# A change to a kernel

A Trainium2 kernel in raw Bass. Each change is traced through the code before it is run; then its result is given, and at the end why.

## The inputs

The reference program's inputs, by name, type and shape:

~~~text
x: float32 [8, 256, 512]
ctx_2048: float32 [8, 256, 512]
L0_xattn_Wq: float32 [512, 512]
L0_xattn_Wk: float32 [128, 512]
L0_xattn_Wv: float32 [128, 512]
L0_xattn_Wfc: float32 [512, 512]
L0_xattn_bfc: float32 [512]
L0_ffn_gate_weight: float32 [8, 512]
L0_ffn_gate_w: float32 [8, 352, 512]
L0_ffn_up_w: float32 [8, 352, 512]
L0_ffn_down_w: float32 [8, 512, 352]
L0_ffn_sh_gate_w: float32 [704, 512]
L0_ffn_sh_up_w: float32 [704, 512]
L0_ffn_sh_down_w: float32 [512, 704]
~~~

## The kernel

This version passes the check below. Parts that the changes do not touch are left out, as marked.

~~~python
from contextlib import ExitStack
import concourse.bass as bass
from concourse import mybir
F32 = mybir.dt.float32
BF16 = mybir.dt.bfloat16
I32 = mybir.dt.int32
F16 = mybir.dt.float16
ALU = mybir.AluOpType
ACT = mybir.ActivationFunctionType
AX = mybir.AxisListType
P = 128
D = 512
KD = D // P
BATCH, SEQ = 8, 256
T = BATCH * SEQ
TILES = T // P
HEADS, GROUPS, HD = 32, 8, 16
# ... lines 18 to 20 left out
NE, F = 8, 352
SH = 2
FT = [(0, 128), (128, 128), (256, 96)]
GU_W = KD * 2 * F
HALF = GU_W // 2
CUTS = 2 * (NE + SH)
X_SCALE = 1024.0
TOP_EXP = 14
NF = len(FT)
FP = NF * P
DN_W = NF * D
ROOT_BITS = float(0x5F3759DF + (15 << 23))
SLOTS = 2 * T // P + NE - 1
BLOCKS, BT = 4, 512
TPB = BT // P
# ... lines 36 to 41 left out
MG, HH, UB = 2, 2, BT // SEQ
UG = MG * UB
# ... lines 44 to 46 left out
Q_BANKS = ((1, 2, 3, 4),) * 3 + ((2, 3, 4, 2),)
ONE = 2.0 ** 15
Q_CUT = 2.0 ** -20
K_TOP = 11
FILLS = 4
VW = 32
FREE = 16
HELD = 5
# ... lines 55 to 60 stand in the diff
        return nc.dram_tensor(name, shape, dt, kind="Internal").ap()
    q_parts = dram("q_parts", (2, KD, BLOCKS, P, BT), F16)
    k_parts = dram("k_parts", (2, BLOCKS, P, BT), F16)
# ... lines 64 to 74 left out
    with ExitStack() as ctx:
        def sb(name, shape, dt=F32):
            return ctx.enter_context(nc.sbuf_tensor("sb_" + name, shape, dt))
        def sem(name):
            return ctx.enter_context(nc.semaphore(name))
        psum = ctx.enter_context(nc.psum_tensor("psum", [P, 8 * 512], F32))
        bank = [psum[:, i * 512:(i + 1) * 512] for i in range(8)]
        weights = sb("weights", [P, (NE + SH) * (GU_W + DN_W)])
        GU0, DN0 = 0, NE * GU_W
        SHGU0 = NE * (GU_W + DN_W)
        SHDN0 = SHGU0 + SH * GU_W
        def words(at, n):
            return weights[:, at:at + n]
# ... lines 88 to 90 left out
        RING = (0, 1, 2, 3, 4, 0, 1, 3, 2, 0)
# ... lines 92 to 105 left out
        at = 0
# ... lines 107 to 114 left out
        at = DN0 + (NE - HELD) * DN_W
# ... lines 116 to 126 left out
        at = P1_0
        wq_sb = words(at, KD * D).rearrange("p (k n) -> p k n", k=KD)
        at += KD * D
        wkv_sb = words(at, KD * 2 * P).rearrange("p (k n) -> p k n", k=KD)
        at += KD * 2 * P
        wq_words = words(at, KD * D)
        wq16 = wq_words.bitcast(F16).rearrange("p (s k n) -> p s k n", s=2, k=KD)
        at += KD * D
        parts = [words(at + s * BT, BT).bitcast(F16).rearrange("p (s t) -> p s t", s=2) for s in range(3)]
# ... lines 136 to 152 stand in the diff
        assert at == SHGU0
        rows = sb("rows", [P, 8 * D])
        def row(i):
            return rows[:, i * D:(i + 1) * D]
        ident = sb("ident", [P, P])
# ... lines 158 to 161 left out
        gw_sb = sb("gw_sb", [P, KD, NE])
        zero_row = sb("zero_row", [P, D])
# ... lines 164 to 172 stand in the diff
        h_sum = sb("h_sum", [P, 2])
# ... lines 174 to 185 stand in the diff
        stats = sb("stats", [P, TPB, 6])
# ... lines 187 to 196 left out
        def small(at, n):
            return rows[:, 3 * D + at:3 * D + at + n]
        mx = [small(s * NM, NM) for s in range(2)]
        o_rec = small(2 * NM, TPB * HPG).rearrange("p (a h) -> p a h", a=TPB)
        kq_max, kq_top = small(80, 5), small(96, 5)
        kq_all = [small(88 + s, 1)[0:1] for s in range(2)]
        kq_exp, kq_scale_i, kq_inv_i = small(104, 5).bitcast(I32), small(112, 5).bitcast(I32), small(120, 5).bitcast(I32)
        kq_scale, kq_inv, exp_scale = small(112, 5), small(120, 5), small(128, BLOCKS)
        kq_row = [small(136 + s * P, P)[0:1] for s in range(2)]
        mvs = [mv[:], small(400, 2 * TPB).rearrange("p (a c) -> p a c", c=2)]
# ... lines 207 to 213 stand in the diff
        res_in, x2_sb, xn2_sb = [row(0), row(1)], [row(2), row(3)], [row(4), row(5)]
        lnT = [row(6), row(7)]
        xb_sb = lnT
        ln16 = [zero_row[:].bitcast(F16), ln16_sb[:].bitcast(F16)]
# ... lines 218 to 235 left out
        logits, score, pos = route[:, 0], route[:, 1], route[:, 2]
# ... lines 237 to 255 left out
        slot_tok = sb("slot_tok", [P, SLOTS], I32)
        reverse = sb("reverse", [P, NE])
        lane_i = grank[:].rearrange("p t g -> p (t g)")[:, 0:2 * TILES].bitcast(I32)
        slot_lane = gmax[:].rearrange("p t g -> p (t g)")[:, 0:2 * TILES]
        slot_block = gmax[:].rearrange("p t g -> p (t g)")[:, 2 * TILES:4 * TILES]
        lane_hot = rows[:, 4 * D:8 * D].bitcast(F16).rearrange("p (n l) -> p n l", l=P)
        block_tok = [a.bitcast(F16)[:, 0:TILES * SLOTS].rearrange("p (t m) -> p t m", m=SLOTS)
# ... lines 263 to 269 stand in the diff
        h_raw, h_square, h_factor, h_rooted = sem("h_raw"), sem("h_square"), sem("h_factor"), sem("h_rooted")
# ... lines 271 to 275 left out
        x_ld = [sem(f"x_ld{s}") for s in range(3)]
# ... lines 277 to 280 left out
        kq_ready, v_ready, v_free = sem("kq_ready"), sem("v_ready"), sem("v_free")
        part1, rest_done = sem("part1"), sem("rest_done")
        xT_high, ln_scales, ln_pool = sem("xT_high"), sem("ln_scales"), sem("ln_pool")
        wq_square, wq_high, wq_low = sem("wq_square"), sem("wq_high"), sem("wq_low")
# ... lines 285 to 290 stand in the diff
        ot_ready = sem("ot_ready")
# ... lines 292 to 296 left out
        a_ld, A_SEEN = (kq_t, kq_all_done, kq_row_done, kq_tt), BLOCKS + 1
        r_ld = [sem(f"r_ld{s}") for s in range(2)]
        ota_ready, ota_evac, fc_ready, xb_done = sem("ota_ready"), sem("ota_evac"), sem("fc_ready"), sem("xb_done")
        xb_ld = [sem(f"xb_ld{s}") for s in range(2)]
        xb_st = [sem(f"xb_st{s}") for s in range(2)]
        x2_done, ln2_factors, ln2_done = sem("x2_done"), sem("ln2_factors"), sem("ln2_done")
        lnt_ready, lnt_evac, gate_ready, gate_evac = sem("lnt_ready"), sem("lnt_evac"), sem("gate_ready"), sem("gate_evac")
# ... lines 304 to 307 left out
        half_max_done, w_max_done, w_max_t, w_max_b0, w_max_b, w_max_tt, scale_done = (
            sem("half_max_done"), sem("w_max_done"), sem("w_max_t"), sem("w_max_b0"), sem("w_max_b"), sem("w_max_tt"), sem("scale_done"))
        gu_ld = [sem(f"gu_ld{s}") for s in range(3)]
        gu_first, gu_scaled, gu_cut, gu_cut_v = sem("gu_first"), sem("gu_scaled"), sem("gu_cut"), sem("gu_cut_v")
        ln16_done, xt_first, x_cut_high = sem("ln16_done"), sem("xt_first"), sem("x_cut_high")
        soft_in, soft_exp, sel_done, pre_ready, slots_done, offs_done = (
            sem("soft_in"), sem("soft_exp"), sem("sel_done"), sem("pre_ready"), sem("slots_done"), sem("offs_done"))
# ... lines 315 to 321 stand in the diff
        g_ready, u_ready, sil_done = sem("g_ready"), sem("u_ready"), sem("sil_done")
# ... lines 323 to 326 left out
        lx_ld, LX_SEEN = c_ld, (16, 32)
# ... lines 328 to 334 stand in the diff
        last_hT = [bank[6 + a].bitcast(F16)[:, 0:FP].rearrange("p (j t) -> p j t", j=NF) for a in range(2)]
        XT_BANK, FIRST_ROWS = 7, 4
        TOTAL = PA + PB + PC
        def early_done(m):
# ... lines 339 to 344 stand in the diff
        @block.sync
        def _(sp):
# ... lines 347 to 356 left out
            def load_x_block(n):
                if n >= 3:
                    sp.wait_ge(xT_ready, TPB * (n - 2))
                sp.dma_start(x_in[n % 3], x_blocks[n]).then_inc(x_ld[n % 3], 16)
# ... lines 361 to 379 left out
                sp.dma_start(dst.rearrange("s p t -> p s t"), parts[par]).then_inc(parts_st[par], 16)
# ... lines 381 to 386 stand in the diff
            def load_down(e):
                if e < NE - 1:
                    sp.dma_start(dn_raw(e + 1), wdn[e]).then_inc(dn_ld_late if e in (5, 6) else dn_ld, 16)
                else:
                    for j, to in enumerate((zero_row, ln16_sb, dn_tail)):
                        sp.dma_start(to[:], wdn[e, :, j * D:(j + 1) * D]).then_inc(dn_ld_last, 16)
# ... lines 393 to 405 left out
            for n in range(BLOCKS):
                if n + 2 < BLOCKS:
# ... lines 408 to 410 left out
                for l in range(KQ):
# ... lines 412 to 417 stand in the diff
                                sp.wait_ge(parts_st[b], FREE + 16 * len(range(b, KQ, 3)))
                            sp.wait_ge(kones, 2 * 4)
                        load_unit(0, first_units[n, l])
            for b in range(3):
                sp.wait_ge(parts_st[b], FREE + 16 * len(range(b, BLOCKS * KQ, 3)))
            sp.wait_ge(kq_ready, KQ * BLOCKS)
# ... lines 424 to 428 left out
            def store_attn(u):
                sp.wait_ge(attn_done, UG * (u + 1))
                n, m = u // KD, u % KD
# ... lines 432 to 438 stand in the diff
                sp.wait_ge(st_ready, u * UG * FILLS)
# ... lines 440 to 445 left out
            def load_res_rows(b, s):
                sp.dma_start(res_in[s], xb_dram[bass.ds(b * 2 + s, 1)].rearrange("o p d -> (o p) d")).then_inc(r_ld[s], 16)
# ... lines 448 to 635 left out
        def _(pool):
# ... lines 637 to 641 left out
            nc.gpsimd.memset(zero_row[:], 0.0).then_inc(consts, 1)
# ... lines 643 to 658 left out
            pool.wait_ge(v_ones, 2 * BLOCKS)
# ... lines 660 to 664 left out
            for n in range(2, BLOCKS):
                pool.wait_ge(ln_scales, n - 1)
# ... lines 667 to 672 stand in the diff
                nc.gpsimd.dma_start(stage_p2[c % 2], wgu[h // 2, :, h % 2 * HALF:(h % 2 + 1) * HALF]).then_inc(gu_ld[c % 2], 16)
            def load_held(h):
                nc.gpsimd.dma_start(stage_p3[h % 3], wgu[h // 2, :, h % 2 * HALF:(h % 2 + 1) * HALF]).then_inc(gu_ld[h % 3], 16)
            def scaled_weights(c):
                return stage_p2[c % 2] if c < CUTS_P2 else stage_p3[(c - CUTS_P2) % 3], w_scale[:, cut_order[c] // 2:cut_order[c] // 2 + 1]
            def scale_weights(c):
                stage, scale = scaled_weights(c)
                pool.wait_ge(gu_first, c + 1)
                nc.gpsimd.tensor_tensor(stage, stage, scale.broadcast_to([P, HALF]), ALU.mult).then_inc(gu_scaled, 1)
            def pool_cuts(c):
                return c + 1 if c < CUTS_P2 else CUTS_P2 + (c - CUTS_P2) // 2 + 1
            def second_part(c):
# ... lines 685 to 687 left out
                nc.gpsimd.tensor_tensor(low, stage, high, ALU.subtract).then_inc(gu_cut, 1)
                pool.wait_ge(gu_cut, pool_cuts(c))
            def cut_weights(c):
                stage, scale = scaled_weights(c)
                high, _ = cut_place(cut_order[c])
                pool.wait_ge(gu_ld[c % 2], 16 * (c // 2 + 1))
                nc.gpsimd.tensor_tensor(high, stage, scale.broadcast_to([P, HALF]), ALU.mult).then_inc(gu_first, 1)
# ... lines 695 to 698 left out
            pool.wait_ge(kq_ready, KQ * BLOCKS)
            pool.wait_ge(scale_done, 1)
            for b in range(3):
                pool.wait_ge(parts_st[b], FREE + 16 * len(range(b, BLOCKS * KQ, 3)))
# ... lines 703 to 709 left out
            def add_bias(i):
                pool.wait_ge(xb_ld[i % 2], i // 2 * 16 + 16)
                nc.gpsimd.tensor_tensor(xb_sb[i % 2], xb_sb[i % 2], bfc_sb, ALU.add).then_inc(xb_done, 1)
# ... lines 713 to 721 stand in the diff
                if t + 1 < TILES:
                    load_x(t + 1)
                add_bias(t)
            def dn_second(e, count, pieces):
                pool.wait_ge(dn_high, count)
                n = DN_W // len(pieces)
# ... lines 728 to 731 left out
                for j, raw in enumerate(pieces):
                    part = nc.gpsimd.tensor_tensor(dn_place(e, 1)[:, j * n:(j + 1) * n], raw,
                                                   dn_place(e, 0)[:, j * n:(j + 1) * n], ALU.subtract)
                part.then_inc(dn_cut, 1)
            pool.wait_ge(attn_done, UNITS * UG)
# ... lines 737 to 744 stand in the diff
                else:
                    pool.wait_ge(gu_cut_v, h // 2 + 1)
# ... lines 747 to 753 stand in the diff
            nc.gpsimd.iota(tok_id, [[P, TILES]], base=0, channel_multiplier=1,
                           allow_small_or_imprecise_dtypes=True).then_inc(iotas, 1)
            def gather_slot(m):
                if m >= 2:
                    pool.wait_ge(xt_ready, m - 1)
                nc.gpsimd.indirect_dma_start(
                    out=slot_in[m % 2], out_offset=None, in_=xn2_rows,
                    in_offset=bass.IndirectOffsetOnAxis(ap=slot_tok[:, m:m + 1], axis=0)).then_inc(slot_ld[m % 2], 16)
# ... lines 762 to 768 left out
            for q in range(2 * EARLY):
# ... lines 770 to 774 left out
                for to, idx in ((gather_1[q], p1_i), (gather_2[q], p2_i)):
                    nc.gpsimd.indirect_dma_start(
                        out=to, out_offset=None, in_=slot_y,
                        in_offset=bass.IndirectOffsetOnAxis(ap=idx[:, t:t + 1], axis=0)).then_inc(gat_ld[q % 4], 16)
        @block.scalar
        def _(act):
            act.dma_start(x_in[0], x_blocks[0]).then_inc(x_ld[0], 16)
# ... lines 782 to 784 left out
            def cut_first(n, l):
# ... lines 786 to 790 left out
                nc.scalar.activation(parts[par][:, 0, :], bank[Q_BANKS[n][l - 1] if l else 0], ACT.Copy,
                                     scale=(kq_scale[:, n:n + 1] if l == 0 else Q_CUT)).then_inc(part1, 1)
# ... lines 793 to 795 left out
            def square_half(h):
                act.wait_ge(max_ld[h % 4], 16 * (h // 4 + 1))
                nc.scalar.activation(max_stage[h % 4], max_stage[h % 4], ACT.Square,
                                     accum_out=half_max[:, h:h + 1]).then_inc(half_max_done, 1)
# ... lines 800 to 804 left out
            def xT_first(n, a):
                act.wait_ge(xT_ready, n * TPB + a + 1)
                nc.scalar.activation(xnT[n % 2][:, 0, :, a * P:(a + 1) * P],
                                     bank[XT_BANKS[a]].rearrange("p (k t) -> p k t", k=KD), ACT.Copy,
                                     scale=X_SCALE).then_inc(xT_high, 1)
            def wq_first(m):
                cols = slice(m * P, (m + 1) * P)
                nc.scalar.activation(wq16[:, 0, :, cols], wq_sb[:, :, cols], ACT.Copy,
                                     scale=kq_scale[:, WQ:WQ + 1]).then_inc(wq_high, 1)
            def v_out(n):
# ... lines 815 to 821 stand in the diff
                act.wait_ge(wq_ld[s], 16)
                nc.scalar.activation(wq_words[:, 2 * s * D:2 * (s + 1) * D], wq_sb[:, 2 * s:2 * s + 2, :].rearrange("p k n -> p (k n)"),
                                     ACT.Square, accum_out=wq_squares[:, s:s + 1]).then_inc(wq_squared, 1)
            SQUARES = ((1, 1, 1, 1, 1), (2, 2, 0, 1, 0), (2, 1, 1, 1, 0), (2, 1, 1, 1, 0))
            h = 0
            for n in range(BLOCKS):
# ... lines 828 to 840 left out
                if n == BLOCKS - 1:
                    neg_max_rows(0, 0, 0)
# ... lines 843 to 848 stand in the diff
                    cut_first(n, l)
# ... lines 850 to 852 left out
                    if n == 1 and l == 2:
                        std_block(3)
                        nc.scalar.activation(warm, ident[:, 0:TPB], ACT.Exp)
            def attn_out(G):
# ... lines 857 to 859 left out
                nc.scalar.copy(o_raw[G % 4], bank[6][:, 0:SEQ]).then_inc(pv_evac, 1)
            exp_by = [nc.scalar.alloc_register(f"exp_by{n}") for n in range(BLOCKS)]
            act.wait_ge(rest_done, KQ * BLOCKS + 1)
            for n in range(BLOCKS):
                nc.scalar.reg_load(exp_by[n], exp_scale[0:1, n:n + 1].bitcast(I32))
            for G in range(UNITS * UG):
                n = G // (UG * KD)
                for f in range(FILLS):
# ... lines 868 to 871 left out
                    nc.scalar.activation(probs[G % 2][:, kt, pair * 512:(pair + 1) * 512], bank[4 + f % 2], ACT.Exp,
                                         scale=exp_by[n]).then_inc(exp_done, 1)
                if G > 0:
# ... lines 875 to 889 stand in the diff
            def ln2_out(t, s):
                act.wait_ge(ln2_factors, t + 1)
                act.wait_ge(xn2_stored[s], t // 2 * 16 + FREE)
                nc.scalar.activation(xn2_sb[s], x2_sb[s], ACT.Identity, scale=rstd[:, s:s + 1],
# ... lines 894 to 896 left out
            attn_out(UNITS * UG - 1)
# ... lines 898 to 903 stand in the diff
                for j, raw in enumerate(pieces):
                    n = DN_W // len(pieces)
                    part = nc.scalar.activation(dn_place(e, 0)[:, j * n:(j + 1) * n], raw, ACT.Copy, scale=dn_scale[:, e:e + 1])
                part.then_inc(dn_high, 1)
            def first_part(h):
                act.wait_ge(gu_ld[h % 3], (16 * CUTS_P2 // 2 if h % 3 < 2 else 0) + h // 3 * 16 + 16)
                nc.scalar.activation(cut_place(h)[0], stage_p3[h % 3], ACT.Copy,
                                     scale=w_scale[:, h // 2:h // 2 + 1]).then_inc(gu_first, 1)
            for t in range(2, TILES):
# ... lines 913 to 920 left out
                if t == 2:
                    act.wait_ge(scale_done, 2)
# ... lines 923 to 926 left out
            def silu(w, par, n, inv):
# ... lines 928 to 930 left out
                nc.scalar.activation(silu_out[par], two_parts(bank[GU_BANKS[par][0]]), ACT.Silu, scale=inv).then_inc(sil_done, 1)
            def square(w, par):
                act.wait_ge(h_raw, w + 1)
                nc.scalar.activation(bank[GU_BANKS[par][0]][:, 0:F], bank[GU_BANKS[par][1]][:, 0:F], ACT.Square,
                                     accum_out=h_sum[:, par:par + 1]).then_inc(h_square, 1)
            def hidden_high(w, par):
                act.wait_ge(h_factor, w + 1)
                nc.scalar.activation(h16[par][:, 0, 0:F], bank[GU_BANKS[par][1]][:, 0:F], ACT.Copy,
                                     scale=h_scale[:, par:par + 1]).then_inc(h_high, 1)
# ... lines 940 to 1000 left out
        def _(pe):
            def project_k(n):
# ... lines 1003 to 1005 left out
                for k in range(KD):
                    if n == 0:
                        pe.wait_ge(c_first[k], 32)
                    mm = nc.tensor.matmul(bank[0], wkv_sb[:, k, 0:P], cxT[n % 2][:, k, :], start=(k == 0), stop=(k == KD - 1))
                mm.then_inc(kq_ready, 1)
            def project_v(n, a):
                for k in range(KD):
                    mm = nc.tensor.matmul(bank[5][:, a * P:(a + 1) * P], cxT[n % 2][:, k, a * P:(a + 1) * P],
# ... lines 1014 to 1016 left out
            def project_q(n, m, between=None):
# ... lines 1018 to 1027 left out
                for k in range(KD):
                    for i, (xp, wp) in enumerate(((0, 0), (0, 1), (1, 0))):
                        mm = nc.tensor.matmul(bank[Q_BANKS[n][m]], wq16[:, wp, k, m * P:(m + 1) * P], xnT[n % 2][:, xp, k, :],
# ... lines 1031 to 1118 left out
            def pv_part(G, kt):
# ... lines 1120 to 1125 left out
                for c in range(HPG):
                    mm = nc.tensor.matmul(bank[6][VW * c:VW * (c + 1), 0:SEQ], v_now,
# ... lines 1128 to 1148 left out
            pe.wait_ge(v_free, BLOCKS + 1)
# ... lines 1150 to 1152 left out
            for G in range(UNITS * UG):
# ... lines 1154 to 1169 left out
                if has_max:
                    if G == 0:
                        pe.wait_ge(rest_done, KQ * (BLOCKS + 1))
# ... lines 1173 to 1179 left out
                pv_part(G, 0)
# ... lines 1181 to 1197 stand in the diff
            def out_project(t, s):
                pe.wait_ge(ota_evac, t + 1)
# ... lines 1200 to 1212 stand in the diff
                tr.then_inc(lnt_ready, 1)
            def gate(t, s):
                pe.wait_ge(lnt_evac, t + 1)
                if not (isinstance(t, int) and t < 2):
                    pe.wait_ge(gate_evac, t - 1)
                for k in range(KD):
                    mm = nc.tensor.matmul(bank[6 + s][:, 0:NE], lnT[s][:, k * P:(k + 1) * P], gw_sb[:, k, :],
                                          start=(k == 0), stop=(k == KD - 1))
                mm.then_inc(gate_ready, 1)
            pe.wait_ge(max_done, UNITS * 2 * UG)
# ... lines 1223 to 1229 stand in the diff
                out_project(t, t)
# ... lines 1231 to 1237 stand in the diff
                                        ident[0:NE + SH, 0:NE + SH]).then_inc(w_max_tt, 1)
            for t in range(2, 4):
                if t == 3:
                    pe.wait_ge(scale_done, 2)
# ... lines 1242 to 1258 left out
            def gate_up(w, par, x_T, gu):
                if not (isinstance(w, int) and w < 2):
                    pe.wait_ge(h_cut, w - 1)
                for which, ready in ((0, g_ready), (1, u_ready)):
                    for k in range(KD):
                        for n, (xp, wp) in enumerate(((0, 0), (0, 1), (1, 0))):
                            mm = nc.tensor.matmul(bank[GU_BANKS[par][which]][:, 0:F],
                                                  x_T[:, xp * D + k * P:xp * D + (k + 1) * P], gu(wp, k, which),
                                                  start=(k == 0 and n == 0), stop=(k == KD - 1 and n == 2))
                    mm.then_inc(ready, 1)
            def down(w, par, n, dn):
# ... lines 1270 to 1272 left out
                for j in range(NF):
                    for n, (hp, wp) in enumerate(((0, 0), (0, 1), (1, 0))):
                        mm = nc.tensor.matmul(bank[Y_BANKS[par]][:], hT[par][:, hp, j, :], dn(wp, j),
# ... lines 1276 to 1317 left out
            def fill_table():
                pe.wait_ge(hot_ready, 1)
                for n in range(2 * TILES):
                    mm = nc.tensor.matmul(bank[XT_BANK][:, 2 * P:2 * P + SLOTS], lane_hot[:, n, :],
# ... lines 1322 to 1411 left out
        def _(dve):
            def chain(start):
                count = [0]
                def link(ins):
                    count[0] += 1
                    ins.then_inc(step, 1)
                    dve.wait_ge(step, start + count[0])
# ... lines 1419 to 1575 left out
            def dn_abs_max(i):
                dve.wait_ge(ring_ld[RING[i]], 16 * (ring_turn(i) + 1))
                nc.vector.tensor_reduce(dn_max[:, i:i + 1], ring(i), AX.X, ALU.max,
                                        apply_absolute_value=True).then_inc(dn_max_done, 1)
            assert CUTS == KQ * BLOCKS
# ... lines 1581 to 1587 stand in the diff
                nc.vector.tensor_scalar(w_inv_i[:], w_exp[:], float((TOP_EXP + 10) << 23), None,
                                        ALU.subtract).then_inc(scale_done, 1)
            for G in range(UNITS * UG):
                u, j = G // UG, G % UG
                has_max, has_next = u + 2 < UNITS, u + 1 < UNITS
                if not has_max:
                    dn_abs_max((u - UNITS + 2) * UG + j)
# ... lines 1595 to 1597 left out
                    neg_max_part(u + 1, (u + 1) % 2)
                if j % 2 == 1 and G > 2:
# ... lines 1600 to 1623 stand in the diff
                if isinstance(t, int) and t < 2:
                    dve.wait_ge(xb_done, TILES - 1 + t)
                else:
                    dve.wait_ge(r_ld[s], n * 16)
                dve.wait_ge(x2_stored[s], n * 16 + FREE)
# ... lines 1629 to 1651 stand in the diff
            nc.vector.tensor_reduce(dn_max_all[:], bank[5][0:NE + SH, 0:P], AX.X, ALU.max).then_inc(w_max_b0, 1)
            dve.wait_ge(w_max_b0, 2)
            nc.vector.tensor_copy(w_max_rows, dn_max_all[:].broadcast_to([NE + SH, P])).then_inc(w_max_b, 1)
# ... lines 1655 to 1658 left out
            def second_part(h):
                dve.wait_ge(gu_first, CUTS_P2 + h + 1)
                high, low = cut_place(h)
                nc.vector.scalar_tensor_tensor(low, stage_p3[h % 3], w_scale[:, h // 2:h // 2 + 1], high,
                                               ALU.mult, ALU.subtract).then_inc(gu_cut_v, 1)
            for t in range(2, TILES):
# ... lines 1665 to 1671 stand in the diff
                return ap.unsqueeze(axis).broadcast_to(shape[:axis] + [n] + shape[axis:])
            def hidden(w, par, inv):
# ... lines 1674 to 1677 left out
            def hidden_factor(w, par):
                dve.wait_ge(h_square, w + 1)
                nc.vector.tensor_scalar(h_scale_i[:, par:par + 1], h_sum[:, par:par + 1].bitcast(I32), -0.5, ROOT_BITS,
                                        ALU.mult, ALU.add).then_inc(h_factor, 1)
                dve.wait_ge(h_factor, w + 1)
                nc.vector.reciprocal(h_root[:, par:par + 1], h_scale[:, par:par + 1]).then_inc(h_rooted, 1)
            def hidden_low(w, par):
                dve.wait_ge(h_high, w + 1)
                nc.vector.scalar_tensor_tensor(h16[par][:, 1, 0:F], bank[GU_BANKS[par][1]][:, 0:F], h_scale[:, par:par + 1],
                                               h16[par][:, 0, 0:F], ALU.mult, ALU.subtract).then_inc(h_cut, 1)
# ... lines 1688 to 1692 left out
            def add_down(w, par, col, to):
                dve.wait_ge(dn_done, w + 1)
                dve.wait_ge(y_factor, w + 1)
                nc.vector.scalar_tensor_tensor(to, bank[Y_BANKS[par]][:], y_scale[:, col:col + 1], to,
                                               ALU.mult, ALU.add).then_inc(y_evac, 1)
            def shared_dn_inv(c):
                return dn_inv[:, NE + c:NE + c + 1]
            def softmax_in():
                dve.wait_ge(gate_evac, TILES)
                link(nc.vector.tensor_reduce(t_tile[:, 0, :], logits, AX.X, ALU.max))
                nc.vector.tensor_tensor(score, logits, bc(t_tile[:, 0, :], 2, NE), ALU.subtract).then_inc(soft_in, 1)
# ... lines 1704 to 1842 left out
            def early_hidden(w):
                hidden(w, w % 2, shared_inv(w % 2))
                if w >= 3:
                    early_sum(w - 3)
# ... lines 1847 to 1853 stand in the diff
            softmax_out()
# ... lines 1855 to 2105 left out
~~~

## The check

Each version is built for the chip and then run in the instruction-level simulator with its race detector on. The run must end, and the outputs must be finite and agree with the reference within bounds. A version can fail by a data race, a semaphore race, a deadlock, NaN or inf, wrong values, a read of memory that it has not written, or a refusal by the build. The simulator fills memory that was never written with NaN and refuses most reads of bytes that still belong to an earlier tile. The race detector takes semaphore waits and drains, with what follows from them, as order. Queue order serves between TensorE's matmuls and transposes, except in the row-tile case below; on another engine it does not order a compute instruction's write after an earlier compute instruction's read, whatever the distance. It also counts as data races, when nothing orders them, two engines on one PSUM bank and 32-partition quadrant, reads included; two matmuls from different row tiles of one tiling mode into one bank and quadrant; and two Pool instructions in which different Q7 cores both read or both write the same 16 partitions, the cores being counted from each operand's start partition. A wait on an engine's compute instruction covers its earlier compute instructions. Most reads of SBUF or PSUM bytes last written under another tensor's name are refused, padding included.

## Change 1, to the kernel above

~~~diff
--- before.py
+++ after.py
@@ -55,6 +55,9 @@
 CUTS_P2 = CUTS - 2 * HELD
 EARLY = TILES // 2
 CUT_W = 8
+V_COLS, FC_COL = NE + SH, NE + SH + 2
+TOPS = NE + SH + 3
+FC_STEPS = 3
 PA, PB, PC = SH * EARLY, SLOTS, SH * (TILES - EARLY)
 def build(nc, x, ctxT, wqT, wkvT, wfcT, bfc, gwT, wgu, wdn, out):
     def dram(name, shape, dt=F32):
@@ -136,17 +139,22 @@
         at += 3 * BT
         max_stage = [words(at + s * HALF, HALF) for s in range(4)]
         at += 4 * HALF
+        assert at >= DN0 + DN_W
+        wfc_words = words(at, KD * D)
+        wfc_raw = [words(at + k * D, D) for k in range(KD)]
+        fc_sums = words(at + KD * D, D)
+        at += (KD + 1) * D
         assert at <= KV_0
         assert P1_0 + HALF <= GU0 + HELD * GU_W
         stage_p2 = [words(P1_0, HALF), words(P3_0 + KD * D, HALF)]
         stage_p3 = [words(KV_0 + s * HALF, HALF) for s in range(2)] + [words(DN0 + DN_W, HALF)]
         assert KV_0 + 2 * HALF <= P3_0
         at = P3_0
-        wfc_sb = words(at, KD * D).rearrange("p (k n) -> p k n", k=KD)
+        wfc16 = words(at, KD * D).bitcast(F16).rearrange("p (k s n) -> p k s n", k=KD, s=2)
         at += KD * D
         a_in = [words(at + s * D, D) for s in range(2)]
         at += 2 * D
-        oT = [words(at + s * D, D).rearrange("p (k t) -> p k t", k=KD) for s in range(2)]
+        oT = [words(at + s * D, D).bitcast(F16).rearrange("p (s k t) -> p s k t", s=2, k=KD) for s in range(2)]
         at += 2 * D
         bfc_sb = words(at, D)
         at += D
@@ -164,9 +172,7 @@
         ln16_sb = sb("ln16_sb", [P, D])
         dn_tail = sb("dn_tail", [P, D])
         a_in += [dn_tail[:], bfc_sb]
-        dn_max = sb("dn_max", [P, NE + SH])
         dn_max_all = sb("dn_max_all", [NE + SH, 1])
-        dn_exp = sb("dn_exp", [P, NE + SH], I32)
         dn_scale_i = sb("dn_scale_i", [P, NE + SH], I32)
         dn_inv_i = sb("dn_inv_i", [P, NE + SH], I32)
         dn_scale, dn_inv = dn_scale_i[:].bitcast(F32), dn_inv_i[:].bitcast(F32)
@@ -174,12 +180,14 @@
         h_scale_i = sb("h_scale_i", [P, 2], I32)
         h_scale = h_scale_i[:].bitcast(F32)
         h_root = sb("h_root", [P, 2])
-        half_max = sb("half_max", [P, CUTS])
-        w_max = sb("w_max", [P, NE + SH])
-        w_max_all = sb("w_max_all", [NE + SH, 1])
-        w_exp = sb("w_exp", [P, NE + SH], I32)
-        w_scale_i = sb("w_scale_i", [P, NE + SH], I32)
-        w_inv_i = sb("w_inv_i", [P, NE + SH], I32)
+        half_max = sb("half_max", [P, 2 * TOPS])
+        w_max = sb("w_max", [P, TOPS])
+        w_max_all = sb("w_max_all", [TOPS, 1])
+        w_exp = sb("w_exp", [P, TOPS], I32)
+        w_scale_i = sb("w_scale_i", [P, TOPS], I32)
+        w_inv_i = sb("w_inv_i", [P, TOPS], I32)
+        fc_inv = half_max[:, 0:2]
+        dn_max, dn_exp = w_max[:, 0:NE + SH], w_exp[:, 0:NE + SH]
         w_scale, w_inv = w_scale_i[:].bitcast(F32), w_inv_i[:].bitcast(F32)
         inv_slot = sb("inv_slot", [P, SLOTS + 1, 2])
         inv_now = sb("inv_now", [P, 2, 2])
@@ -207,7 +215,7 @@
         rstds, warm = [rstd[:], small(408, TPB)], small(416, TPB)
         wq_squares = small(420, 2)
         WQ = BLOCKS
-        w_max_first = small(136 + P, P)[0:NE + SH]
+        w_max_first = small(136 + P, P)[0:TOPS]
         nm = [rows[0:NM, 4 * D + s * P:4 * D + (s + 1) * P].bitcast(F16)
               .rearrange("p (s t) -> p s t", s=2) for s in range(2)]
         MXT = 2 * P
@@ -263,7 +271,7 @@
                      for a in (zero_row[:], ln16_sb[:])]
         gu_off = sb("gu_off", [P, SLOTS + 1], I32)
         dn_off = sb("dn_off", [P, SLOTS + 1], I32)
-        w_q, w_fc = sem("w_q"), sem("w_fc")
+        fc_ld, w_fc = sem("fc_ld"), sem("w_fc")
         ring_ld = [sem(f"ring_ld{s}") for s in range(5)]
         dn_ld, dn_ld_late, dn_max_done = sem("dn_ld"), sem("dn_ld_late"), sem("dn_max_done")
         dn_high, dn_scaled, dn_cut = sem("dn_high"), sem("dn_scaled"), sem("dn_cut")
@@ -285,6 +293,9 @@
         kq_max_done, kq_t, kq_all_done, kq_row_done, kq_tt, kq_read, kq_scaled = (
             sem("kq_max_done"), sem("kq_t"), sem("kq_all_done"), sem("kq_row_done"), sem("kq_tt"), sem("kq_read"), sem("kq_scaled"))
         parts_st = [sem(f"parts_st{b}") for b in range(3)]
+        fc_square, SQUARE_SEEN = ln_pool, (BLOCKS - 2) * TPB
+        fc_cut, CUT_SEEN = wq_low, KD
+        ot_cut, LOW_SEEN = wq_high, KD
         st_ld = [sem(f"st_ld{s}") for s in range(4)]
         kones, v_ones = sem("kones"), sem("v_ones")
         max_ready, max_done, mxt_ready = sem("max_ready"), sem("max_done"), sem("mxt_ready")
@@ -315,7 +326,7 @@
         wq_ld, NM_SEEN = nm_in[0:2], (16, 16, 0, 0)
         wq_squared, SOFT_SEEN = soft_in, 2
         iotas, hot_ready, table_ready, toks_done = sem("iotas"), sem("hot_ready"), sem("table_ready"), sem("toks_done")
-        dn_ld_last, FC_SEEN = w_fc, 48
+        dn_ld_last, FC_SEEN = w_fc, 32
         x2_ld, sx_ld, MAX_SEEN = max_ld[0:2], max_ld[2:4], 16 * CUTS // 4
         SX_SEEN = MAX_SEEN + 16 * EARLY // 2
         base_st = [sem(f"base_st{s}") for s in range(2)]
@@ -328,7 +339,7 @@
         cx2_ld, CX2_SEEN = c_first, 32
         gat_ld = [sem(f"gat_ld{q}") for q in range(4)]
         out_done = sem("out_done")
-        out_st, OUT_SEEN = x_ld + [w_q], (32, 16, 16, 0)
+        out_st, OUT_SEEN = x_ld + [fc_ld], (32, 16, 16, 16)
         B0, C0 = PA, PA + PB
         GU_BANKS = [(0, 1), (2, 3)]
         Y_BANKS = [4, 5]
@@ -339,6 +350,8 @@
             return 2 * m if m < 3 else 2 * m - 1
         def late_done(m):
             return 2 * m + 1 if m < 2 else 2 * m + 2
+        def out_scale(t):
+            return w_scale[:, V_COLS + t // EARLY:V_COLS + t // EARLY + 1]
         def shared_inv(c):
             return w_inv[:, NE + c:NE + c + 1]
         block = ctx.enter_context(nc.Block())
@@ -381,6 +394,8 @@
             def load_ring(i):
                 if i in (3, 4):
                     sp.wait_ge(pv_ready, 3 * UNITS * UG // BLOCKS)
+                if RING[i] in (1, 2):
+                    sp.wait_ge(fc_cut, CUT_SEEN + FC_STEPS * KD)
                 if i in RING_AFTER:
                     sp.wait_ge(dn_max_done, RING_AFTER[i] + 1)
                 sp.dma_start(ring(i), wdn[i]).then_inc(ring_ld[RING[i]], 16)
@@ -412,6 +427,8 @@
                     store_parts(n, l)
                     if KQ * n + l + 4 < CUTS:
                         load_half(KQ * n + l + 4)
+                    if (n, l) == (2, 0):
+                        sp.dma_start(wfc_words, wfcT.rearrange("p k n -> p (k n)")).then_inc(fc_ld, 16)
                     if (n, l) in first_units:
                         if n == 1:
                             for b in range(3):
@@ -432,7 +449,6 @@
                 sp.dma_start(attn_dram[n * TPB:(n + 1) * TPB, :, m * P:(m + 1) * P].rearrange("a p c -> p a c"),
                              attn_u[u % 2]).then_inc(attn_st[u % 2], 16)
             nm_rows(1)
-            sp.dma_start(wfc_sb, wfcT).then_inc(w_fc, 16)
             sp.dma_start(bfc_sb, bfc.partition_broadcast(P)).then_inc(w_fc, 16)
             sp.dma_start(gw_sb[:], gwT).then_inc(w_fc, 16)
             for u in range(1, UNITS - 3):
@@ -667,6 +683,20 @@
                 for a in range(TPB):
                     nc.gpsimd.tensor_scalar(x_in[n % 3][:, a, :], x_in[n % 3][:, a, :], mvs[n % 2][:, a, 0:1],
                                             rstds[n % 2][:, a:a + 1], ALU.subtract, ALU.mult).then_inc(ln_pool, 1)
+            pool.wait_ge(fc_ld, 16)
+            nc.gpsimd.tensor_tensor(fc_sums, wfc_raw[0], wfc_raw[0], ALU.mult).then_inc(fc_square, 1)
+            for k in range(1, KD):
+                nc.gpsimd.tensor_tensor(zero_row[:], wfc_raw[k], wfc_raw[k], ALU.mult).then_inc(fc_square, 1)
+                pool.wait_ge(fc_square, SQUARE_SEEN + 2 * k)
+                nc.gpsimd.tensor_tensor(fc_sums, fc_sums, zero_row[:], ALU.add).then_inc(fc_square, 1)
+                pool.wait_ge(fc_square, SQUARE_SEEN + 2 * k + 1)
+            n, done = D, SQUARE_SEEN + 2 * KD - 1
+            while n > 4:
+                n, done = n // 2, done + 1
+                nc.gpsimd.tensor_tensor(fc_sums[:, 0:n], fc_sums[:, 0:n], fc_sums[:, n:2 * n], ALU.add).then_inc(fc_square, 1)
+                pool.wait_ge(fc_square, done)
+            nc.gpsimd.tensor_tensor(half_max[:, 2 * FC_COL:2 * TOPS], fc_sums[:, 0:2], fc_sums[:, 2:4],
+                                    ALU.add).then_inc(fc_square, 1)
             cut_order = list(range(2 * HELD, CUTS)) + list(range(2 * HELD))
             def load_cut(c):
                 h = cut_order[c]
@@ -713,9 +743,18 @@
                 pool.wait_ge(xb_done, i + 1)
                 if bias_order[i] >= 2:
                     nc.gpsimd.dma_start(xb_dram[bias_order[i]], xb_sb[i % 2]).then_inc(xb_st[i % 2], 16)
-            pool.wait_ge(w_fc, 48)
+            def cut_fc(k):
+                scale = w_scale[:, FC_COL:FC_COL + 1].broadcast_to([P, D])
+                nc.gpsimd.tensor_tensor(wfc16[:, k, 0, :], wfc_raw[k], scale, ALU.mult).then_inc(fc_cut, 1)
+                pool.wait_ge(fc_cut, CUT_SEEN + FC_STEPS * k + 1)
+                nc.gpsimd.tensor_tensor(wfc_raw[k], wfc_raw[k], scale, ALU.mult).then_inc(fc_cut, 1)
+                pool.wait_ge(fc_cut, CUT_SEEN + FC_STEPS * k + 2)
+                nc.gpsimd.tensor_tensor(wfc16[:, k, 1, :], wfc_raw[k], wfc16[:, k, 0, :], ALU.subtract).then_inc(fc_cut, 1)
+            pool.wait_ge(w_fc, 32)
             load_x(0)
             for t in range(TILES):
+                if t < KD:
+                    cut_fc(t)
                 if t < CUTS_P2:
                     pool.wait_ge(nm_done, t + 3)
                     cut_weights(t)
@@ -737,8 +776,13 @@
             pool.wait_ge(dn_max_done, NE + SH)
             for h in range(3):
                 load_held(h)
+            def cut_rows(t):
+                pool.wait_ge(lnt_evac, t + 1)
+                nc.gpsimd.tensor_tensor(ln16[t % 2][:, D:2 * D], lnT[t % 2], ln16[t % 2][:, 0:D],
+                                        ALU.subtract).then_inc(ln16_done, 1)
             for c in range(CUTS_P2, CUTS):
                 h = c - CUTS_P2
+                cut_rows(h)
                 if h % 2 == 0:
                     scale_weights(c)
                     second_part(c)
@@ -747,7 +791,10 @@
                 if h + 3 < 2 * HELD:
                     load_held(h + 3)
             for c in range(SH):
+                cut_rows(2 * HELD + c)
                 dn_second(NE + c, c + 1, [dn_raw((NE + c) % 3)])
+            for t in range(2 * HELD + SH, TILES):
+                cut_rows(t)
             pool.wait_ge(pre_ready, 1)
             nc.gpsimd.iota(lane_iota, [[1, P]], base=0, channel_multiplier=0,
                            allow_small_or_imprecise_dtypes=True).then_inc(iotas, 1)
@@ -815,7 +862,10 @@
                 act.wait_ge(v_ready, n + 1)
                 act.wait_ge(v_ones, 2 * n + 2)
                 nc.scalar.copy(v_res[n][:, :, :, 0:HD],
-                               bank[5].rearrange("p (a g c) -> p a g c", a=TPB, g=GROUPS)).then_inc(v_free, 1)
+                               bank[5].rearrange("p (a g c) -> p a g c", a=TPB, g=GROUPS))
+            def v_square(n):
+                nc.scalar.activation(bank[5], bank[5], ACT.Square,
+                                     accum_out=half_max[:, 2 * V_COLS + n:2 * V_COLS + n + 1]).then_inc(v_free, 1)
             nc.scalar.activation(warm, ident[:, 0:TPB], ACT.Sqrt)
             std_block(0)
             def wq_square_part(s):
@@ -843,6 +893,7 @@
                 for i in range(SQUARES[n][0]):
                     square_half(h)
                     h += 1
+                v_square(n)
                 if n < 2:
                     std_block(1 + n)
                 for l in range(1, KQ):
@@ -875,15 +926,17 @@
                     attn_out(G - 1)
             def ot_evac(t, s):
                 act.wait_ge(ota_ready, t + 1)
-                nc.scalar.copy(oT[s], bank[s][:].rearrange("p (k t) -> p k t", k=KD)).then_inc(ota_evac, 1)
+                nc.scalar.activation(oT[s][:, 0], bank[s][:].rearrange("p (k t) -> p k t", k=KD), ACT.Copy,
+                                     scale=out_scale(t)).then_inc(ota_evac, 1)
             def lnt_out(t, s, stored):
                 act.wait_ge(lnt_ready, t + 1)
                 act.wait_ge(lnt_stored[s], stored * 16 + FREE)
                 nc.scalar.activation(ln16[s][:, 0:D], bank[4 + s][:], ACT.Copy, scale=X_SCALE)
-                nc.scalar.copy(lnT[s], bank[4 + s][:]).then_inc(lnt_evac, 1)
+                nc.scalar.activation(lnT[s], bank[4 + s][:], ACT.Copy, scale=X_SCALE).then_inc(lnt_evac, 1)
             def gate_out(t, s):
                 act.wait_ge(gate_ready, t + 1)
-                nc.scalar.copy(logits[:, bass.ds(t, 1), :], bank[6 + s][:, 0:NE].unsqueeze(1)).then_inc(gate_evac, 1)
+                nc.scalar.activation(logits[:, bass.ds(t, 1), :], bank[6 + s][:, 0:NE].unsqueeze(1), ACT.Copy,
+                                     scale=1.0 / X_SCALE).then_inc(gate_evac, 1)
             def std2(t):
                 act.wait_ge(var_done, t + (BLOCKS + 1))
                 nc.scalar.activation(std[:, 0:1], var_e[:, 0:1], ACT.Sqrt).then_inc(std_done, 1)
@@ -898,6 +951,7 @@
             nc.scalar.activation(warm, ident[:, 0:TPB], ACT.Sqrt)
             for t in range(2):
                 ot_evac(t + 1, (t + 1) % 2)
+            for t in range(2):
                 std2(t)
                 ln2_out(t, t)
             def dn_first(e, pieces):
@@ -1181,17 +1235,17 @@
                 if G == 1:
                     pe.wait_ge(w_max_done, 1)
                     pe.wait_ge(nm_done, 2)
-                    nc.tensor.transpose(bank[7][0:NE + SH, 0:P], w_max[:], ident[:]).then_inc(w_max_t, 1)
+                    nc.tensor.transpose(bank[7][0:TOPS, 0:P], w_max[:], ident[:]).then_inc(w_max_t, 1)
                 if G == 2:
                     pe.wait_ge(w_max_b, 1)
-                    nc.tensor.transpose(bank[7][:, P:P + NE + SH], w_max_first,
-                                        ident[0:NE + SH, 0:NE + SH]).then_inc(w_max_tt, 1)
+                    nc.tensor.transpose(bank[7][:, P:P + TOPS], w_max_first,
+                                        ident[0:TOPS, 0:TOPS]).then_inc(w_max_tt, 1)
             LAST = UNITS * UG - 1
             def ot_transpose(t, r, n):
                 s = r % 2
                 pe.wait_ge(a_ld[r], n * 16 + (16 + A_SEEN))
                 if not (isinstance(t, int) and t < 2):
-                    pe.wait_ge(ota_evac, t - 1)
+                    pe.wait_ge(ot_cut, t + (LOW_SEEN - 1))
                 for k in range(KD):
                     tr = nc.tensor.transpose(bank[s][:, k * P:(k + 1) * P], a_in[r][:, k * P:(k + 1) * P], ident[:])
                 tr.then_inc(ota_ready, 1)
@@ -1200,13 +1254,18 @@
                 if not (isinstance(t, int) and t < 2):
                     pe.wait_ge(x2_done, t - 1)
                 for k in range(KD):
-                    mm = nc.tensor.matmul(bank[2 + s][:], oT[s][:, k, :], wfc_sb[:, k, :],
-                                          start=(k == 0), stop=(k == KD - 1))
+                    for wp in range(2):
+                        nc.tensor.matmul(bank[2 + s][:], oT[s][:, 0, k, :], wfc16[:, k, wp, :],
+                                         start=(k == 0 and wp == 0), stop=False)
+                pe.wait_ge(ot_cut, t + (LOW_SEEN + 1))
+                for k in range(KD):
+                    mm = nc.tensor.matmul(bank[2 + s][:], oT[s][:, 1, k, :], wfc16[:, k, 0, :],
+                                          start=False, stop=(k == KD - 1))
                 mm.then_inc(fc_ready, 1)
             def ln_transpose(t, s):
                 pe.wait_ge(ln2_done, t + 1)
                 if not (isinstance(t, int) and t < 2):
-                    pe.wait_ge(ln16_done, t - 1)
+                    pe.wait_ge(lnt_evac, t - 1)
                 for k in range(KD):
                     tr = nc.tensor.transpose(bank[4 + s][:, k * P:(k + 1) * P], xn2_sb[s][:, k * P:(k + 1) * P],
                                              ident[:])
@@ -1223,7 +1282,8 @@
             ot_transpose(0, 0, 0)
             pv_part(LAST, 1)
             ot_transpose(1, 1, 0)
-            pe.wait_ge(w_fc, 48)
+            pe.wait_ge(w_fc, 32)
+            pe.wait_ge(fc_cut, CUT_SEEN + FC_STEPS * KD)
             for t in range(2):
                 if t == 1:
                     ot_transpose(2, 2, 0)
@@ -1231,7 +1291,7 @@
                 if t == 0:
                     pair_transpose(LAST - 1)
                     pe.wait_ge(dn_max_done, NE + SH)
-                    nc.tensor.transpose(bank[5][0:NE + SH, 0:P], dn_max[:], ident[:]).then_inc(w_max_t, 1)
+                    nc.tensor.transpose(bank[5][0:NE + SH, 0:P], dn_max, ident[:]).then_inc(w_max_t, 1)
                 else:
                     pe.wait_ge(w_max_b, 2)
                     nc.tensor.transpose(bank[5][:, P:P + NE + SH], w_max_rows,
@@ -1581,7 +1641,7 @@
             link = chain(links)
             def expert_scales():
                 dve.wait_ge(w_max_tt, 1)
-                link(nc.vector.tensor_scalar(w_max[:], bank[7][:, P:P + NE + SH], 2.0 ** -100, None, ALU.max))
+                link(nc.vector.tensor_scalar(w_max[:], bank[7][:, P:P + TOPS], 2.0 ** -100, None, ALU.max))
                 link(nc.vector.tensor_scalar(w_exp[:], w_max[:].bitcast(I32), 0.5, float(127 << 22), ALU.mult, ALU.add))
                 link(nc.vector.tensor_scalar(w_exp[:], w_exp[:], 0x7F800000, None, ALU.bitwise_and))
                 nc.vector.tensor_scalar(w_scale_i[:], w_exp[:], -1.0, float((2 * 127 + TOP_EXP) << 23), ALU.mult, ALU.add)
@@ -1600,24 +1660,31 @@
                     normalise(G - 3)
                 if G == 1:
                     dve.wait_ge(half_max_done, CUTS)
+                    dve.wait_ge(v_free, BLOCKS + 1)
+                    dve.wait_ge(fc_square, SQUARE_SEEN + 2 * KD + 7)
                     nc.vector.tensor_reduce(w_max[:], half_max[:].rearrange("p (e h) -> p e h", h=2), AX.X,
                                             ALU.max).then_inc(w_max_done, 1)
                     dve.wait_ge(w_max_t, 1)
-                    nc.vector.tensor_reduce(w_max_all[:], bank[7][0:NE + SH, 0:P], AX.X, ALU.max).then_inc(w_max_b0, 1)
+                    nc.vector.tensor_reduce(w_max_all[:], bank[7][0:TOPS, 0:P], AX.X, ALU.max).then_inc(w_max_b0, 1)
                     dve.wait_ge(w_max_b0, 1)
-                    nc.vector.tensor_copy(w_max_first, w_max_all[:].broadcast_to([NE + SH, P])).then_inc(w_max_b, 1)
+                    nc.vector.tensor_copy(w_max_first, w_max_all[:].broadcast_to([TOPS, P])).then_inc(w_max_b, 1)
                 if has_max:
                     reduce(u + 2, u % 2, j, 1)
                 if G == 2:
                     expert_scales()
+            def out_low(t):
+                dve.wait_ge(ota_evac, t + 1)
+                nc.vector.scalar_tensor_tensor(oT[t % 2][:, 1], bank[t % 2][:].rearrange("p (k t) -> p k t", k=KD), out_scale(t),
+                                               oT[t % 2][:, 0], ALU.mult, ALU.subtract).then_inc(ot_cut, 1)
+            out_low(0)
+            dn_abs_max(2 * UG)
+            out_low(1)
+            dn_abs_max(2 * UG + 1)
+            dve.wait_ge(scale_done, 1)
+            link(nc.vector.tensor_scalar(fc_inv, w_inv[:, V_COLS:V_COLS + 2], w_inv[:, FC_COL:FC_COL + 1], X_SCALE * X_SCALE,
+                                         ALU.mult, ALU.mult))
             links += link.count[0]
-            dn_abs_max(2 * UG)
-            dn_abs_max(2 * UG + 1)
             normalise(UNITS * UG - 2)
-            def cut_rows(t, s):
-                dve.wait_ge(lnt_evac, t + 1)
-                nc.vector.scalar_tensor_tensor(ln16[s][:, D:2 * D], bank[4 + s], X_SCALE, ln16[s][:, 0:D],
-                                               ALU.mult, ALU.subtract).then_inc(ln16_done, 1)
             def residual_norm(t, s, n):
                 link = chain(t * LN2_STEPS + links)
                 dve.wait_ge(fc_ready, t + 1)
@@ -1629,23 +1696,24 @@
                 if not (isinstance(t, int) and t < 2):
                     dve.wait_ge(ln2_done, t - 1)
                 residual = xb_sb[s] if isinstance(t, int) and t < 2 else res_in[s]
-                nc.vector.tensor_tensor(x2_sb[s], bank[2 + s][:], residual, ALU.add).then_inc(x2_done, 1)
+                nc.vector.scalar_tensor_tensor(x2_sb[s], bank[2 + s][:], fc_inv[:, t // EARLY:t // EARLY + 1], residual,
+                                               ALU.mult, ALU.add).then_inc(x2_done, 1)
                 dve.wait_ge(x2_done, t + 1)
                 link(nc.vector.bn_stats(stats[:, 0, :], x2_sb[s]))
                 link(nc.vector.bn_aggr(mv[:, s, :], stats[:, 0, :]))
                 nc.vector.tensor_scalar(var_e[:, 0:1], mv[:, s, 1:2], EPS, None, ALU.add).then_inc(var_done, 1)
-                if not (isinstance(t, int) and t < 2):
-                    cut_rows(t - 2, s)
+                if t != 1 and t + 1 < TILES:
+                    out_low(max(t + 1, 2))
                 dve.wait_ge(std_done, t + (BLOCKS + 1))
                 newton(link, 1, rstd[:, s:s + 1])
                 nc.vector.tensor_scalar(ln2_shift[:, s:s + 1], mv[:, s, 0:1], rstd[:, s:s + 1], -1.0,
                                         ALU.mult, ALU.mult).then_inc(ln2_factors, 1)
             def down_scales(link):
                 dve.wait_ge(w_max_tt, 2)
-                link(nc.vector.tensor_scalar(dn_max[:], bank[5][:, P:P + NE + SH], 2.0 ** -100, None, ALU.max))
-                link(nc.vector.tensor_scalar(dn_exp[:], dn_max[:].bitcast(I32), 0x7F800000, None, ALU.bitwise_and))
-                nc.vector.tensor_scalar(dn_scale_i[:], dn_exp[:], -1.0, float((2 * 127 + TOP_EXP) << 23), ALU.mult, ALU.add)
-                nc.vector.tensor_scalar(dn_inv_i[:], dn_exp[:], float(TOP_EXP << 23), None,
+                link(nc.vector.tensor_scalar(dn_max, bank[5][:, P:P + NE + SH], 2.0 ** -100, None, ALU.max))
+                link(nc.vector.tensor_scalar(dn_exp, dn_max.bitcast(I32), 0x7F800000, None, ALU.bitwise_and))
+                nc.vector.tensor_scalar(dn_scale_i[:], dn_exp, -1.0, float((2 * 127 + TOP_EXP) << 23), ALU.mult, ALU.add)
+                nc.vector.tensor_scalar(dn_inv_i[:], dn_exp, float(TOP_EXP << 23), None,
                                         ALU.subtract).then_inc(scale_done, 1)
             residual_norm(0, 0, 0)
             dve.wait_ge(w_max_t, 2)
@@ -1665,7 +1733,6 @@
                 residual_norm(t, t % 2, t // 2)
                 if t % 2 == 1 and t < 2 * HELD + 2:
                     second_part(t - 2)
-            cut_rows(TILES - 2, 0)
             link = route_link = chain(links + LN2_STEPS * TILES)
             def bc(ap, axis, n):
                 shape = list(ap.shape)
@@ -1847,7 +1914,6 @@
                 hidden_factor(w, w % 2)
             early_hidden(0)
             early_low(0)
-            cut_rows(TILES - 1, 1)
             early_hidden(1)
             softmax_in()
             early_low(1)
~~~

### Trace

1. Inventory, in diff order.
- Constants: V_COLS=10, FC_COL=12, TOPS=13, FC_STEPS=3.
- Layout: wfc_words/fc_sums placed after max_stage; wfc16 and oT become fp16 high/low pairs.
- dn_max and dn_exp become slices of w_max and w_exp; the half_max/w_* tensors grow to 26 and 13 columns; fc_inv is half_max[:, 0:2].
- Semaphores: w_q becomes fc_ld; fc_square reuses ln_pool, fc_cut wq_low, ot_cut wq_high; FC_SEEN 48→32, OUT_SEEN last entry 0→16.
- SP: load_ring waits fc_cut; wfc is loaded at (n,l)==(2,0).
- Pool: squares and sums wfc; adds cut_fc; takes over cut_rows.
- ACT: v_square on bank 5; ot_evac, lnt_out and gate_out gain scales; ot_evac(2) moves before std2(0).
- PE: TOPS-wide transposes in bank 7; three-product out_project; new waits.
- DVE: out_low, fc_inv, scaled residual; cut_rows removed.

2. Space and columns. Halves fill half_max columns 0..19; v_square(n) writes 20+n, so 20..23; Pool writes 24:26. Pairwise reduction gives w_max columns 0..12. TILES=16 and EARLY=8, so out_scale(t) picks column 10 for blocks 0,1 and 11 for blocks 2,3. The transposes use bank 7 columns 0:128 and 128:141, below MXT=256. Indices agree.

3. fc_square counts. SQUARE_SEEN=2·4=8 matches the eight printed ln_pool increments for n=2,3. The first square gives +1; k=1..3 give +2 each, so +7 = 2·KD−1. Halving runs n=256,128,64,32,16,8,4: seven steps, +14. The last add makes +15, and DVE waits 2·KD+7=15. Each in-place add is preceded by a wait. zero_row is overwritten here by Pool; whether an unseen early reader of its zeros has finished is in left-out lines.

4. cut_fc. Per k there are three increments with waits at 4+3k+1 and 4+3k+2. The second op overwrites wfc_raw[k], which the first read, and `pool.wait_ge(fc_cut, CUT_SEEN + FC_STEPS * k + 1)` orders that write after the read. PE waits 4+12=16. wfc_raw's ring overwriters wait the same 16. Where load_ring(1) stands on SP relative to the nm_rows calls that Pool's nm_done waits need is left out, so no deadlock can be shown.

5. v_square. The copy that used to carry v_free is now:
`nc.scalar.copy(v_res[n][:, :, :, 0:HD], bank[5]...)` with no increment.
The new instruction is `nc.scalar.activation(bank[5], bank[5], ACT.Square, accum_out=...).then_inc(v_free, 1)`.
The copy reads all of bank 5; the square then writes all of bank 5, on the same engine. Is that write ordered after the copy's read? v_square begins without any wait. The stated check says queue order on ACT does not order a write after an earlier read, whatever the distance. The Trainium skill on PSUM says ACT's queue is strict FIFO, which concerns issue and not this ordering under the check.

6. Could another wait cover it? The copy has no semaphore of its own, so only an ACT wait depending on a later ACT instruction could. Trace n=0: SQUARES[0][0]=1, so directly before v_square(0) stands square_half(0), whose wait is `max_ld[0] >= 16`. That is the first load of the half stage, with no link to bank 5's copy. For n=1, h=5 follows the five squares of block 0: max_ld[1]≥32, then max_ld[2]≥32 for h=6. Those loads may wait half_max_done, but only for the earlier squares 1 and 2, issued before v_out(1). The half_max_done increments of these squares are not waited by ACT in the printed lines. At n=3 neg_max_rows comes in between, and its body is not seen.

7. Lines 828 to 840, which call v_out and other block work, are left out. A wait there after v_out that chains through PE or DVE to a later ACT instruction could order the pair, but no printed line gives one, and the diff adds none. On the printed lines the pair is unordered, a write-after-read race on PSUM. The square's values would still be right; the detector is what objects.

8. Scales. w_scale=2^(14−e) and w_inv=2^(e−24). fc_inv=w_inv_v·w_inv_fc·2^20=2^(e_v+e_fc−28), the exact inverse of both scales. lnT carries 1024 and gate_out divides by X_SCALE. Pool's low part is lnT−high, both scaled. Numbers agree.

9. oT and banks 0,1. ACT evacuates t; out_low(t) waits ota_evac t+1, so the two engines do not read the bank together. ot_transpose(2) waits ot_cut≥5, which is out_low(0). out_project(0) waits ot_cut≥5 also. The t=0 call makes out_low(2), t=1 none, t=2 out_low(3), t=14 out_low(15). Every tile appears once.

10. Deadlock at the start. DVE out_low(1) needs ota_evac 2; ot_transpose(1) precedes PE's fc_cut wait. dn_abs_max then gives dn_max_done 10 for PE and Pool. ACT ot_evac(2) needs ot_transpose(2), which needs out_low(0) only, so moving it before std2(0) closes no cycle in what is printed.

11. cut_rows on Pool. Calls run 0..9, 10..11, 12..15, so ln16_done still rises sixteen times in order. lnT[s]'s next writer waits lnt_stored; its store is in lines not shown, but a store of both halves has to follow ln16_done. PE's bank 4+s reuse waits lnt_evac, raised after both ACT reads.

12. Aliases. fc_inv overwrites half_max columns 0:2 after the reduce; DVE meanwhile waited w_max_t, which PE raises after w_max_done. down_scales rewrites dn_exp after `dve.wait_ge(scale_done, 1)`, which covers the earlier reads of w_exp. links now includes the fc_inv step before any later chain starts, so that counter holds.

13. Weighing. Only step 5 leaves a pair that no printed wait orders: bank 5 read by the v_out copy and overwritten by v_square on ACT, in block 0 first. It would be met early, before the attention phase. Unseen points (zero_row's early reader, load_ring's place, a chain inside lines 828 to 840) leave doubt. The forecast is a data race reported on PSUM bank 5.

Verdict before the run: it fails with a data race (chance of passing: 27 in 100).

### Result

The version passed the check. It also gave the right result on a Trainium2 chip.

## Why change 1 passed

A near version deadlocked:

~~~text
DeadlockException: Deadlock detected!
simulate(): machine quiescent with 26 timeline(s) still parked — deadlock:
  core 0 I-1430: parked on SemWait { wait: SyncWait { sync_type: semaphore, id: 198, ant_name: Some("lnt_evac"), wait_mode: sem_ge_imm, wait_value: Some(1), wait_reg: None }, receive_overhead_ns: 35 }
  core 0 I-2738: parked on SemWait { wait: SyncWait { sync_type: semaphore, id: 195, ant_name: Some("ln2_factors"), wait_mode: sem_ge_imm, wait_value: Some(1), wait_reg: None }, receive_overhead_ns: 4 }
[cut]
~~~

From that version to this one:

~~~diff
--- before.py
+++ after.py
@@ -952,4 +952,5 @@
             for t in range(2):
                 ot_evac(t + 1, (t + 1) % 2)
+            for t in range(2):
                 std2(t)
                 ln2_out(t, t)
~~~

The place that could most easily have broken is tile 2's hand-over between ACT and DVE.

In `residual_norm(0, 0, 0)`, DVE raises `var_done`, then runs `out_low(max(t + 1, 2))`, that is `out_low(2)`. It opens with `dve.wait_ge(ota_evac, t + 1)`, so `ota_evac` must reach 3. Only afterwards does DVE raise `ln2_factors`. ACT's `ln2_out(0, 0)` waits `ln2_factors` at 1, and `ot_evac(2, 0)` is what raises `ota_evac` to 3.

The second `for t in range(2):` puts both `ot_evac` calls ahead of `std2(0)` and `ln2_out(0, 0)`, so no cycle forms. PE reaches `ot_transpose(2, 2, 0)` without needing `ln2_factors`.

The near version kept one loop, so ACT ran `ln2_out(0, 0)` before `ot_evac(2, 0)`. I-2738 is parked on `ln2_factors` at 1, and I-1430 on `lnt_evac` at 1, which fits Pool's `cut_rows(0)`. DVE's wait is cut from the message; by the code it is `ota_evac` at 3, since ACT had passed `std2(0)` and so DVE had raised `var_done` but not `ln2_factors`. The deciding rule comes from the code: a wait must not stand ahead, on its own queue, of the instruction its producer needs.

No race was reported on `bank[5]` between the `v_out` copy and `v_square`; no printed wait orders them. The chip run passed separately.

The trace in hindsight. Steps 5 and 6 rightly found no printed wait between the copy and `nc.scalar.activation(bank[5], bank[5], ACT.Square, ...)`. Step 7 is where the forecast went wrong: it called the pair a write-after-read race, and step 13 turned the lack of a printed wait into a fault. Step 7 had itself noted that the block work around `v_out` was not in view, so the pair was open, not a finding. The passing version has no such reported fault.

Step 10 did visit the moved `ot_evac`, but only asked whether the move closes a cycle. It did not ask what the move prevents. Step 9 listed "t=0 call makes out_low(2)" without noting that it stands before `ln2_factors`. Reading that against `ln2_out`'s `act.wait_ge(ln2_factors, t + 1)` would have shown what the loop split prevents.

Step 10 also says `ot_transpose(2)` needs `out_low(0)` only. On PE's queue it also follows `out_project(0)`, the `fc_cut` wait and `pe.wait_ge(dn_max_done, NE + SH)`, the last met by DVE after `out_low(1)`. None of these needs `ln2_factors`. The recounts in steps 3, 8 and 9 hold.

To carry over. When a change inserts a prefetch for a later tile between two signals of the current tile, check that the other engine issues the later tile's producer before it waits on the second signal. A missing printed wait is an open question, not a race, when the code around the pair is not in view.
